# A change to a kernel

A Trainium2 kernel in raw Bass. Each change is traced through the code before it is run; then its result is given, and at the end why.

## The inputs

From the reference program:

~~~python
kernel_name = 'mk_seq_postln_d1_jaxref_r4_864b27'
_drawn_inputs = setup_inputs
def setup_inputs(seed: int=0):
    np.random.seed(seed)
    _w = jnp.asarray
    def _L0_attn_setup():
        import jax, jax.numpy as jnp
        import numpy as np
        B, L, DM = (4, 512, 256)
        key = jax.random.key(seed)
        ks = jax.random.split(key, 13)
        n = lambda k, shape, s=1.0: jax.random.normal(k, shape, dtype=jnp.float32) * s
        W_SCALE = 0.02
        K_SCALE = 0.02
        return {'u': n(ks[0], (B, L, DM)), 'Wq': n(ks[1], (DM, DM), W_SCALE), 'bq': n(ks[2], (DM,), W_SCALE), 'Wk': n(ks[3], (DM, DM), W_SCALE), 'bk': n(ks[4], (DM,), W_SCALE), 'Wv': n(ks[5], (DM, DM), W_SCALE), 'bv': n(ks[6], (DM,), W_SCALE), 'k_kernel': n(ks[7], (DM, L), K_SCALE), 'k_D': n(ks[8], (DM,)), 'ssm_kernel': n(ks[9], (DM, L), K_SCALE), 'D': n(ks[10], (DM,)), 'Wo': n(ks[11], (DM, DM), W_SCALE), 'bo': n(ks[12], (DM,), W_SCALE)}
    _L0_attn_in = _L0_attn_setup()
    def _L0_ffn_setup():
        import jax, jax.numpy as jnp
        import numpy as np
        import math
        BETA = 0.9
        THRESHOLD = 1.0
        NUM_STEPS = 5
        ALPHA = 2.0
        @jax.custom_vjp
        def spike_fn(u):
            return (u > 0).astype(u.dtype)
        def _spike_fwd(u):
            return (spike_fn(u), u)
        def _spike_bwd(u, g):
            s = jnp.pi / 2.0 * ALPHA * u
            return (g * (ALPHA / 2.0) / (1.0 + s * s),)
        spike_fn.defvjp(_spike_fwd, _spike_bwd)
        key = jax.random.key(seed)
        k1, k2, k3 = jax.random.split(key, 3)
        n_embd = 256
        x = jax.random.normal(k1, (4, 512, n_embd), dtype=jnp.float32)
        W_fc = jax.random.normal(k2, (4 * n_embd, n_embd), dtype=jnp.float32) / math.sqrt(n_embd)
        W_proj = jax.random.normal(k3, (n_embd, 4 * n_embd), dtype=jnp.float32) / math.sqrt(4 * n_embd)
        return {'x': x, 'W_fc': W_fc, 'W_proj': W_proj}
    _L0_ffn_in = _L0_ffn_setup()
    _d = {'L0_attn_u': _L0_attn_in['u'], 'L0_attn_Wq': _L0_attn_in['Wq'], 'L0_attn_bq': _L0_attn_in['bq'], 'L0_attn_Wk': _L0_attn_in['Wk'], 'L0_attn_bk': _L0_attn_in['bk'], 'L0_attn_Wv': _L0_attn_in['Wv'], 'L0_attn_bv': _L0_attn_in['bv'], 'L0_attn_k_kernel': _L0_attn_in['k_kernel'], 'L0_attn_k_D': _L0_attn_in['k_D'], 'L0_attn_ssm_kernel': _L0_attn_in['ssm_kernel'], 'L0_attn_D': _L0_attn_in['D'], 'L0_attn_Wo': _L0_attn_in['Wo'], 'L0_attn_bo': _L0_attn_in['bo'], 'L0_ffn_W_fc': _L0_ffn_in['W_fc'], 'L0_ffn_W_proj': _L0_ffn_in['W_proj']}
    _x0 = _d['L0_attn_u']
    _d['L0_attn_u'] = jax.random.normal(jax.random.fold_in(jax.random.key(seed), 1), (16, 512, 256), dtype=_x0.dtype)
    del _x0
    return _d
def setup_inputs(seed=0):
    import zlib
    import numpy as np
    out = dict(_drawn_inputs(seed))
    spreads = {}
    factors = {'L0_attn_bq': 8.0,
     'L0_attn_bk': 8.0,
     'L0_attn_bv': 8.0,
     'L0_attn_k_kernel': 5.25,
     'L0_attn_k_D': 2.704,
     'L0_attn_ssm_kernel': 5.227}
    for name, (base, spread) in spreads.items():
        noise = np.random.default_rng([zlib.crc32(name.encode()), seed]).standard_normal(out[name].shape)
        drawn = base * np.exp(spread * noise) if base else spread * noise
        out[name] = jnp.asarray(drawn.astype(out[name].dtype))
    for name, factor in factors.items():
        out[name] = (out[name] * factor).astype(out[name].dtype)
    return out
~~~

## The kernel

This version passes the check below. Parts that the changes do not touch are left out, as marked.

~~~python
from contextlib import ExitStack
import concourse.bass as bass
from concourse import mybir
ALU = mybir.AluOpType
ACT = mybir.ActivationFunctionType
F32 = mybir.dt.float32
F16 = mybir.dt.float16
BF16 = mybir.dt.bfloat16
I32 = mybir.dt.int32
AX = mybir.AxisListType
P = 128
B, L, D, F = 16, 512, 256, 1024
NI = L // P
DT = D // P
FT = F // P
TOK = B * L
COL = NI * B
CH = 32
NC = D // CH
G = 8
GPC = CH // G
NG = D // G
HG = G // 2
HP = P // 2
ROWS = P + D * 2 * L
NU = 8
UP = TOK // NU
EPS = 1e-5
X1S = 2.0 ** 10
cW, cK1, cK2, cF, cP, cH, cLK, cLV, cBK, cBV, cL1 = range(11)
NST = 11
# ... lines 32 to 34 left out
    def spikes(bits):
        y = np.array(bits, np.int32).view(np.float32)
        mem, n = np.float32(0.0), 0
        for _ in range(5):
            reset = one if mem > one else np.float32(0.0)
            mem = np.float32(np.float32(np.float32(beta * mem) + y) - reset)
            n += bool(mem > one)
        return n
# ... lines 43 to 53 left out
def build(nc, uT, u, wcat, wk_n, wv_n, bias, bo, k1, k2, kd1, kd2, woT, wf_n, wfT, wpT, out):
    theta = spike_thresholds()
    STAIRS = 2 * len(theta)
    w16_dram = nc.dram_tensor("w16_dram", [P, NC, 2, DT * 3 * CH], F16, kind="Internal").ap()
    kpad_dram = nc.dram_tensor("kpad_dram", [2, 2, ROWS], F16, kind="Internal").ap()
    with ExitStack() as ctx:
        def sb(name, shape, dt):
            return ctx.enter_context(nc.sbuf_tensor(name, shape, dt))
        def sem(name):
            return ctx.enter_context(nc.semaphore(name))
# ... lines 64 to 81 left out
        KB = 256
        arena = sb("arena", [P, 628 * KB // 4], F32)
        at = [0]
        def part(kb, shape, dt, pattern=None, **dims):
            a = arena[:, int(at[0]):int(at[0] + kb * KB)]
            at[0] += kb * KB
            if dt != F32:
                a = a.bitcast(dt)
            return a.rearrange(pattern, **dims) if pattern else a
# ... lines 91 to 97 left out
        causal = part(0.25, None, F16)
        zeros = part(0.25, None, F16)
        bias_b = part(3, None, F32, "p (c s d) -> p c s d", c=NC, s=3)
        T = part(6 * 8, None, F16, "p (k c a n) -> p k c a n", k=6, c=HG, a=2)
# ... lines 102 to 137 left out
        ps = ctx.enter_context(nc.psum_tensor("ps", [P, 8, 512], F32))
        PA = ps[:, 0:4, :]
        PC1 = ps[:, 4:6, :]
        PC2 = ps[:, 6:8, :]
        PT = ps[:, 0:2, :]
        PW = ps[:, 2:4, :]
        PH = ps[:, 4:6, :]
        PD = ps[:, 6:8, :]
# ... lines 146 to 154 left out
        u_hi, u_lo = sem("u_hi"), sem("u_lo")
        t_in = [sem(f"t_in{n}") for n in range(6)]
        t_zero = sem("t_zero")
        c1_masked, c2_masked = sem("c1_masked"), sem("c2_masked")
        c1_copied, c2_copied = sem("c1_copied"), sem("c2_copied")
        c1_half, c2_half = sem("c1_half"), sem("c2_half")
        w16_out = sem("w16_out")
# ... lines 162 to 182 left out
        GC = G * COL
        HC = HG * COL
        ust = qy[:, :].rearrange("p (t n) -> p t n", t=DT)
        def quarter_of(a, quarter):
            return a.rearrange("p (d i b) -> p b i d", d=CH, i=NI)[:, 4 * quarter:4 * quarter + 4]
        def dense(a):
            return a.rearrange("p (b i d) -> p b i d", b=4, i=NI)
        def group_of(s):
            return (s % GPC) * GC
        def shifted(slot):
            t = T[:, slot].rearrange("p c a n -> p (c a) n")
            return t[HP:P, :, HP:L], t[0:HP, :, 0:L - HP]
        PAIR = 2 * GPC
        def phase1(eng, step):
            with eng.Fori(0, NC // 2 - 1) as pair:
                for s in range(PAIR):
                    step(s, pair * PAIR, True)
            last = (NC // 2 - 1) * PAIR
            for s in range(PAIR):
                step(s, last, s < GPC)
        @block.sync
        def _(sp):
# ... lines 205 to 212 left out
            sp.wait_ge(kpad_out, 96)
            def load_windows(conv, half, g):
                row = HG * 2 * L
                first = kpad_dram[conv, 0, P + (2 * g + half) * row:]
                slot = 4 + half if conv else g % 2 * 2 + half
                sp.dma_start(T[0:HP, slot].rearrange("p c a n -> p (c a n)"),
                             bass.AP(first.tensor, first.offset, [[ROWS - HP // 2, 2], [-1, HP // 2], [1, row]])
                             ).then_inc(t_in[slot], 16)
            def load_w(chunk, r):
                sp.dma_start(wcur[:, r].rearrange("p a t x -> p (a t x)"),
                             w16_dram[:, bass.ds(chunk, 1)].rearrange("p c a x -> p (c a x)")
                             ).then_inc(ld_wcur[r], 16)
            for conv, g in ((0, 0), (0, 1), (1, 0)):
                for half in range(2):
                    load_windows(conv, half, g)
            sp.wait_ge(w16_out, 16)
            load_w(0, 0)
            load_w(1, 1)
            for s in range(NG):
                chunk = s // GPC + 2
                if s % GPC == 0 and chunk < NC:
                    sp.wait_ge(proj, GPC * (chunk - 1))
                    load_w(chunk, chunk % 2)
                if s + 2 < NG:
                    for half in range(2):
                        sp.wait_ge(c1_half, 2 * s + half + 1)
                        load_windows(0, half, s + 2)
                if s:
                    for half in range(2):
                        sp.wait_ge(c2_half, 2 * s + half - 1)
                        load_windows(1, half, s)
                if s == NG - GPC:
                    sp.wait_ge(proj, GPC * NC)
                    sp.dma_start(wf_nat, wf_n.rearrange("(t p) n -> p t n", p=P)).then_inc(ld_f, 16)
                if s == NG - GPC + 1:
                    sp.dma_start(wf_st, wfT.rearrange("(t p) n -> p t n", p=P)).then_inc(ld_f, 16)
                if s == NG - GPC + 2:
                    sp.dma_start(wp_st, wpT.rearrange("(t p) n -> p t n", p=P)).then_inc(ld_f, 16)
            sp.dma_start(wo, woT.rearrange("(t p) n -> p t n", p=P)).then_inc(ld_wo, 16)
            sp.dma_start(bo_b[:, 0:D], bo.partition_broadcast(P)).then_inc(ld_wo, 16)
            def load_u(b, r):
                sp.dma_start(ub[:, r], u[bass.ds(b * NI, NI)].rearrange("i p n -> p i n")).then_inc(ld_t[r], 16)
            def store(b, r):
                sp.wait_ge(ob_ready, b + 1)
                sp.dma_start(out[bass.ds(b * NI, NI)].rearrange("i p n -> p i n"), ob[:, r]).then_inc(stored[r], 16)
            load_u(0, 0)
            load_u(1, 1)
            with sp.Fori(0, B // 2 - 1) as pair:
                for r in range(2):
                    b = pair * 2 + r
                    sp.wait_ge(r_ready, b + 1)
                    load_u(b + 2, r)
                    store(b, r)
            store(B - 2, 0)
            store(B - 1, 1)
            for r in range(2):
                sp.wait_ge(stored[r], 16 * (B // 2))
        @block.scalar
        def _(act):
            for c, d in enumerate((kd1, kd2)):
                act.dma_start(kd_st[:, c], d.rearrange("(t p) -> p t", p=P),
                              allow_slow_non_contiguous=True).then_inc(ld_k, 16)
            act.dma_start(bias_b.rearrange("p c s d -> p (c s d)"), bias.partition_broadcast(P)).then_inc(ld_b, 16)
            act.wait_ge(scales1, 1)
            for c in range(2):
                nc.scalar.activation(ksplit[:, c, :, 0], k_st[:, c], ACT.Copy,
                                     scale=s1[:, cK1 + c:cK1 + c + 1]).then_inc(kpad_hi, 1)
            nc.scalar.activation(w16[:, :, 0], w_st, ACT.Copy, scale=s1[:, cW:cW + 1]).then_inc(w_hi, 1)
            act.wait_ge(kpad_lo, 2)
            act.wait_ge(kpad_hi, 2)
            act.wait_ge(kpad_zero, 1)
            for copy in range(2):
                for c in range(2):
                    act.dma_start(kpad_dram[c, copy, P:].rearrange("(t p n) -> p t n", p=P, t=DT),
                                  ksplit[:, c].rearrange("p t a n -> p t (a n)")).then_inc(kpad_out, 16)
                act.dma_start(kpad_dram[:, copy, 0:P], zeros[0:2, :]).then_inc(kpad_out, 16)
            act.wait_ge(w_lo, 1)
            act.wait_ge(w_hi, 1)
            act.dma_start(w16_dram, w16).then_inc(w16_out, 16)
            act.wait_ge(scales2, 1)
            act.wait_ge(w16_out, 16)
            for n in range(NU):
                nc.scalar.activation(u16[:, 0, :, n * UP:(n + 1) * UP], ust[:, :, n * UP:(n + 1) * UP], ACT.Copy,
                                     scale=s2[:, 0:1]).then_inc(u_hi, 1)
            def k_part(quarter, r, n):
                act.wait_ge(ktmp_ready, n + 1)
                nc.scalar.activation(quarter_of(k16[:, r, 0], quarter), dense(ktmp[:, quarter % 2]), ACT.Copy
                                     ).then_inc(k_hi, 1)
            def copy_windows(g):
                for half in range(2):
                    act.wait_ge(c2_masked, 2 * g + half + 1)
                    nc.scalar.activation(*shifted(4 + half), ACT.Copy).then_inc(c2_copied, 1)
            def step(s, base, more, first=False):
                act.wait_ge(kv_ready, base + s + 1)
                nc.scalar.activation(kv16[:, s % 2, 0], vbuf[:, s // GPC, group_of(s):group_of(s) + GC], ACT.Copy
                                     ).then_inc(kv_hi, 1)
                if not first:
                    copy_windows(base + s - 1)
                if more:
                    k_part(s % GPC, (s // GPC + 1) % 2, base + s + GPC)
            act.wait_ge(kpad_out, 96)
            act.wait_ge(w_lo, 1)
            for quarter in range(GPC):
                k_part(quarter, 0, quarter)
            for s in range(PAIR):
                step(s, 0, True, s == 0)
            with act.Fori(1, NC // 2 - 1) as pair:
                for s in range(PAIR):
                    step(s, pair * PAIR, True)
            for s in range(PAIR):
                step(s, NG - PAIR, s < GPC)
            act.wait_ge(ld_f, 48)
            for t in range(FT):
                nc.scalar.activation(junk[:, t * D:(t + 1) * D], wf_nat[:, t], ACT.Square,
                                     accum_out=tmp1[:, 8 + t:9 + t]).then_inc(squares, 1)
            copy_windows(NG - 1)
            act.wait_ge(scales3, 1)
            nc.scalar.activation(wf16[:, 0], wf_st, ACT.Copy, scale=s1[:, cF:cF + 1]).then_inc(f_hi, 1)
            nc.scalar.activation(wp16[:, 0], wp_st, ACT.Copy, scale=s1[:, cP:cP + 1]).then_inc(f_hi, 1)
            def y_turn(i):
                act.wait_ge(y_turned, i + 1)
                nc.scalar.activation(yT, PT, ACT.Copy).then_inc(yT_ready, 1)
            def norm(half, i, r):
                src, dst = (rb, x1[:, r]) if half == 0 else (x2, ob[:, r])
                act.wait_ge((nm_ready, nm2_ready)[half], i + 1)
                for j in range(NI):
                    last = nc.scalar.activation(dst[:, j], src[:, j], ACT.Identity, bias=nm[:, half, j:j + 1],
                                                scale=rs[:, half, j:j + 1])
                last.then_inc((x1_ready, ob_ready)[half], 1)
            def x_turn(i, r):
                act.wait_ge(x_turned, i + 1)
                nc.scalar.activation(x16[:, r, 0], PT, ACT.Copy, scale=X1S).then_inc(x_hi, 1)
            def hidden_relu(i, f):
                act.wait_ge(up_done, i * FT + f + 1)
                if not isinstance(i, int) or i >= 1:
                    act.wait_ge(hh_ready, i * FT + f - FT + 1)
                nc.scalar.activation(rl[:, f], PH[:, f % 2], ACT.Relu, scale=al[:, 4:5]).then_inc(rl_ready, 1)
            def hidden_hi(i, f):
                act.wait_ge(hh_ready, i * FT + f + 1)
                nc.scalar.activation(h16[:, 0, f], hh[:, f % 4], ACT.Copy).then_inc(h_hi, 1)
            def body(i, r, first, last):
                if not last:
                    y_turn(i + 1)
                if not first:
                    act.wait_ge(down_done, i * 2)
                for f in range(FT + 4):
                    if f < FT:
                        hidden_relu(i, f)
                    if f >= 4:
                        hidden_hi(i, f - 4)
                if not first:
                    act_store_wait(i, r)
                    norm(1, i - 1, 1 - r)
                if not last:
                    norm(0, i + 1, 1 - r)
                    x_turn(i + 1, 1 - r)
            def act_store_wait(i, r):
                if isinstance(i, int):
                    if i >= 3:
                        act.wait_ge(stored[1 - r], 16 * ((i - 1) // 2))
                elif r == 0:
                    act.wait_ge(stored[1], (i // 2 if False else stored_turn[0]) * 16)
                else:
                    act.wait_ge(stored[0], stored_turn[1] * 16)
            stored_turn = [0, 0]
            y_turn(0)
            norm(0, 0, 0)
            x_turn(0, 0)
            body(0, 0, True, False)
            body(1, 1, False, False)
            body(2, 0, False, False)
            with act.Fori(1, B // 2 - 1) as pair:
                stored_turn[1] = pair
                body(pair * 2 + 1, 1, False, False)
                stored_turn[0] = pair
                body(pair * 2 + 2, 0, False, False)
            body(B - 1, 1, False, True)
            act.wait_ge(stored[1], 16 * (B // 2 - 1))
            norm(1, B - 1, 1)
        @block.gpsimd
        def _(pool):
            nc.gpsimd.memset(ident[:, :], 0.0).then_inc(id_zero, 1)
            nc.gpsimd.memset(zeros, 0.0).then_inc(kpad_zero, 1)
            nc.gpsimd.memset(causal, 1.0).then_inc(id_zero, 1)
            nc.gpsimd.memset(half_neg[:, :], -0.5).then_inc(id_zero, 1)
            nc.gpsimd.memset(eps[:, :], EPS).then_inc(id_zero, 1)
            pool.wait_ge(id_zero, 4)
            nc.gpsimd.affine_select(out=ident[:, :], in_=ident[:, :], compare_op=ALU.not_equal, fill=1.0,
                                    base=0, pattern=[[-1, P]], channel_multiplier=1).then_inc(id_done, 1)
            nc.gpsimd.affine_select(out=causal, in_=causal, compare_op=ALU.is_ge, fill=0.0,
                                    base=0, pattern=[[1, P]], channel_multiplier=-1).then_inc(id_done, 1)
            pool.wait_ge(st_done, 1)
            nc.gpsimd.partition_all_reduce(gm[:, 0:NST], st[:, 0:NST], P, bass.bass_isa.ReduceOp.max
# ... lines 406 to 409 left out
            def k_part(quarter, r, n):
                pool.wait_ge(k_hi, n + 1)
                nc.gpsimd.tensor_tensor(quarter_of(k16[:, r, 1], quarter), dense(ktmp[:, quarter % 2]),
                                        quarter_of(k16[:, r, 0], quarter), ALU.subtract).then_inc(k_lo, 1)
            def step(s, base, more):
                pool.wait_ge(kv_hi, base + s + 1)
                nc.gpsimd.tensor_tensor(kv16[:, s % 2, 1], vbuf[:, s // GPC, group_of(s):group_of(s) + GC],
                                        kv16[:, s % 2, 0], ALU.subtract).then_inc(kv_lo, 1)
                if more:
                    k_part(s % GPC, (s // GPC + 1) % 2, base + s + GPC)
            for quarter in range(GPC):
                k_part(quarter, 0, quarter)
            phase1(pool, step)
            pool.wait_ge(st2_done, 1)
            nc.gpsimd.partition_all_reduce(gm[:, cF:cF + 3], st[:, cF:cF + 3], P, bass.bass_isa.ReduceOp.max
                                           ).then_inc(gm2_done, 1)
            ysrc = qy[:, :].rearrange("p (d i b) -> p i d b", d=D, i=NI)
            def gather(i, r):
                if not isinstance(i, int):
                    pool.wait_ge(y_turned, i - 1)
                nc.gpsimd.tensor_copy(yst[:, r], ysrc[:, :, :, bass.ds(i, 1)].rearrange("p i d b -> p i (d b)")
                                      ).then_inc(yst_ready, 1)
            def add_bo(i, r, nth):
                pool.wait_ge(ld_t[r], 16 * nth)
                nc.gpsimd.tensor_tensor(ub[:, r], ub[:, r],
                                        bo_b[:, 0:D].unsqueeze(1).to_broadcast([P, NI, D]), ALU.add
                                        ).then_inc(ub_ready, 1)
            def h_part(i, f):
                pool.wait_ge(h_hi, i * FT + f + 1)
                nc.gpsimd.tensor_tensor(h16[:, 1, f], hh[:, f % 4], h16[:, 0, f], ALU.subtract).then_inc(h_lo, 1)
            def root(half, i):
                pool.wait_ge((r_ready, x2_ready)[half], i + 1)
                nc.gpsimd.tensor_tensor(ve[:, half], mv[:, half, :, 1], eps[:, :], ALU.add
                                        ).then_inc(ve_ready[half], 1)
                pool.wait_ge(ve_ready[half], i + 1)
                nc.gpsimd.tensor_tensor(rs[:, half], ve[:, half], half_neg[:, :], ALU.pow
                                        ).then_inc((rs_ready, rs2_ready)[half], 1)
            pool.wait_ge(ld_wo, 32)
            add_bo(0, 0, 1)
            pool.wait_ge(y_ready, NG)
            gather(0, 0)
            gather(1, 1)
            root(0, 0)
            add_bo(1, 1, 1)
            def body(i, r, nth, left):
                for f in range(FT):
                    h_part(i, f)
                if left:
                    root(0, i + 1)
                if left > 1:
                    gather(i + 2, r)
                    add_bo(i + 2, r, nth)
                root(1, i)
            with pool.Fori(0, B // 2 - 1) as pair:
                body(pair * 2, 0, pair + 2, 2)
                body(pair * 2 + 1, 1, pair + 2, 2)
            body(B - 2, 0, 0, 1)
            body(B - 1, 1, 0, 0)
        @block.tensor
        def _(pe):
            def project(quarter, r, n, pieces=None):
                if pieces is not None:
                    pe.wait_ge(u_lo, pieces)
                if not isinstance(n, int) or n >= 1:
                    pe.wait_ge(proj_read, n)
                for b in range(4 * quarter, 4 * quarter + 4):
# ... lines 476 to 485 left out
                last.then_inc(proj, 1)
            def convolve(conv, out, data, s, nth, done):
                for half in range(2):
                    pe.wait_ge((c1_copied, c2_copied)[conv], 2 * nth + half - 1)
                    for c in range(HG):
                        ch = half * HG + c
                        k = 0
                        for delta in range(NI):
# ... lines 494 to 505 left out
            def conv1(s, g, k_ready):
                pe.wait_ge(k_lo, k_ready)
                if not isinstance(g, int) or g >= 2:
                    pe.wait_ge(kv_ready, g - 1)
                convolve(0, PC1[:, s % 2], lambda a, ch: k16[:, s // GPC, a,
                                                             group_of(s) + ch * COL:group_of(s) + (ch + 1) * COL],
                         s, g + 1, c1_half)
            def conv2(s, g):
                pe.wait_ge(kv_lo, g + 1)
                if not isinstance(g, int) or g >= 2:
                    pe.wait_ge(y_ready, g - 1)
                convolve(1, PC2[:, s % 2], lambda a, ch: kv16[:, s % 2, a, ch * COL:(ch + 1) * COL],
                         s, g + 1, c2_half)
            def step(s, base, more, first=False):
                g = base + s
                conv1(s, g, base + (s // GPC + 1) * GPC)
                if more:
                    if s % GPC == 0:
                        pe.wait_ge(ld_wcur[(s // GPC + 1) % 2], (chunk_reg[0] + s // GPC + 1) * 16)
                    project(s % GPC, (s // GPC + 1) % 2, g + GPC)
                if not first:
                    conv2((s - 1) % PAIR, g - 1)
# ... lines 528 to 538 left out
            def turn(src, done):
                for i in range(NI):
                    for t in range(DT):
                        last = nc.tensor.transpose(PT[:, t, i * P:(i + 1) * P], src[:, i, t * P:(t + 1) * P],
                                                   ident[:, :])
                last.then_inc(done, 1)
            def turn_y(i, r):
                pe.wait_ge(yst_ready, i + 1)
                if not isinstance(i, int) or i >= 1:
                    pe.wait_ge(x_lo, i)
                    pe.wait_ge(x_hi, i)
                turn(yst[:, r], y_turned)
            def project_out(i):
                pe.wait_ge(yT_ready, i + 1)
                if not isinstance(i, int) or i >= 1:
                    pe.wait_ge(r_ready, i)
                for j in range(NI):
                    for t in range(DT):
                        last = nc.tensor.matmul(PW[:, j // 2, (j % 2) * D:(j % 2 + 1) * D], yT[:, t, j * P:(j + 1) * P],
                                                wo[:, t], start=(t == 0), stop=(t == DT - 1))
                last.then_inc(wo_done, 1)
            def turn_x(i, r):
                pe.wait_ge(x1_ready, i + 1)
                turn(x1[:, r], x_turned)
            def up(i, r):
                pe.wait_ge(x_hi, i + 1)
                pe.wait_ge(x_lo, i + 1)
                for f in range(FT):
                    if not (isinstance(i, int) and i == 0 and f < 2):
                        pe.wait_ge(rl_ready, i * FT + f - 1)
                    k = 0
# ... lines 570 to 574 left out
                    last.then_inc(up_done, 1)
            def down_part(i, j, f, h, w, first, last):
                return nc.tensor.matmul(PD[:, j // 2, (j % 2) * D:(j % 2 + 1) * D],
                                        h16[:, h, f, j * P:(j + 1) * P], wp16[:, w, f], start=first, stop=last)
            def down_first(i):
                if not isinstance(i, int) or i >= 1:
                    pe.wait_ge(stair, i * STAIRS)
                for f in range(FT):
                    pe.wait_ge(h_hi, i * FT + f + 1)
                    for j in (0, 2):
                        for w in range(2):
                            down_part(i, j, f, 0, w, f == 0 and w == 0, False)
                for f in range(FT):
                    pe.wait_ge(h_lo, i * FT + f + 1)
                    for j in (0, 2):
                        down_part(i, j, f, 1, 0, False, f == FT - 1)
            def down(i, j):
                for f in range(FT):
                    for h, w in ((0, 0), (0, 1), (1, 0)):
                        last = down_part(i, j, f, h, w, f == 0 and (h, w) == (0, 0), f == FT - 1 and h == 1)
                last.then_inc(down_done, 1)
            def body(i, r, last):
                if not last:
                    turn_y(i + 1, 1 - r)
                up(i, r)
                if not last:
                    project_out(i + 1)
                down_first(i)
                down(i, 1)
                if not last:
                    turn_x(i + 1, 1 - r)
                down(i, 3)
# ... lines 607 to 612 left out
            pe.wait_ge(f_hi, 2)
            body(0, 0, False)
            with pe.Fori(0, B // 2 - 1) as pair:
                body(pair * 2 + 1, 1, False)
                body(pair * 2 + 2, 0, False)
            body(B - 1, 1, True)
        @block.vector
        def _(dve):
            links = [0]
            def link(ins):
                links[0] += 1
                ins.then_inc(vlink, 1)
                dve.wait_ge(vlink, links[0])
            def pow2(dst, inv, src, tmp):
                link(nc.vector.tensor_scalar(tmp, src, 1e-12, None, ALU.max))
                link(nc.vector.tensor_scalar(tmp.bitcast(I32), tmp.bitcast(I32), 0x7F800000, None, ALU.bitwise_and))
                link(nc.vector.tensor_scalar(dst.bitcast(I32), tmp.bitcast(I32), -1.0, float(268 << 23),
                                             ALU.mult, ALU.add))
                link(nc.vector.tensor_scalar(inv.bitcast(I32), dst.bitcast(I32), -1.0, float(254 << 23),
                                             ALU.mult, ALU.add))
            nc.vector.memset(T[HP:P].rearrange("p k c a n -> p (k c a) n")[:, :, 0:HP], 0.0).then_inc(t_zero, 1)
            link(nc.vector.memset(st[:, :], 0.0))
            dve.wait_ge(ld_k, 64)
# ... lines 636 to 638 left out
            def max_abs(dst, src, axis=AX.XY):
                link(nc.vector.tensor_reduce(dst, src, axis, ALU.max, apply_absolute_value=True))
            def max_of_row_sums(col, src, n):
                link(nc.vector.tensor_reduce(tmp1[:, 0:n], src, AX.X, ALU.add, apply_absolute_value=True))
                max_abs(st[:, col:col + 1], tmp1[:, 0:n], AX.X)
            for c in range(2):
# ... lines 645 to 658 left out
            for c in range(2):
                dve.wait_ge(kpad_hi, c + 1)
                nc.vector.scalar_tensor_tensor(ksplit[:, c, :, 1], k_st[:, c], s1[:, cK1 + c:cK1 + c + 1],
                                               ksplit[:, c, :, 0], ALU.mult, ALU.subtract).then_inc(kpad_lo, 1)
            for n in range(NU):
                dve.wait_ge(ld_u[n], 16)
                max_abs(um[:, n:n + 1], ust[:, :, n * UP:(n + 1) * UP])
                if n == 0:
                    dve.wait_ge(w_hi, 1)
                    nc.vector.scalar_tensor_tensor(w16[:, :, 1], w_st, s1[:, cW:cW + 1], w16[:, :, 0],
                                                   ALU.mult, ALU.subtract).then_inc(w_lo, 1)
            nc.vector.tensor_reduce(um[:, NU:NU + 1], um[:, 0:NU], AX.X, ALU.max).then_inc(um_done, 1)
            dve.wait_ge(gu_done, 1)
            link(nc.vector.tensor_copy(m2[:, 0:1], gu[:, :]))
            link(nc.vector.tensor_scalar(tmp1[:, 0:1], gu[:, :], gm[:, cLV:cLV + 1], gm[:, cBV:cBV + 1],
                                         ALU.mult, ALU.add))
            link(nc.vector.tensor_scalar(m2[:, 1:2], gu[:, :], gm[:, cLK:cLK + 1], gm[:, cBK:cBK + 1],
                                         ALU.mult, ALU.add))
            link(nc.vector.tensor_scalar(m2[:, 2:3], m2[:, 1:2], gm[:, cL1:cL1 + 1], tmp1[:, 0:1],
                                         ALU.mult, ALU.mult))
            pow2(s2[:, :], i2[:, :], m2[:, 0:3], tmp1[:, 0:3])
            uw = al[:, 1:2]
            link(nc.vector.tensor_tensor(uw, i2[:, 0:1], i1[:, cW:cW + 1], ALU.mult))
            nc.vector.tensor_tensor(al[:, 0:1], uw, s2[:, 1:2], ALU.mult)
            link(nc.vector.tensor_scalar(tmp1[:, 0:1], s2[:, 2:3], i2[:, 1:2], i1[:, cK1:cK1 + 1], ALU.mult, ALU.mult))
            link(nc.vector.tensor_tensor(al[:, 2:3], tmp1[:, 0:1], uw, ALU.mult))
            nc.vector.tensor_scalar(al[:, 3:4], i2[:, 2:3], i1[:, cK2:cK2 + 1], uw, ALU.mult, ALU.mult)
            nc.vector.tensor_scalar(bias_b[:, :, 1:3], bias_b[:, :, 1:3], s2[:, 0:1], s1[:, cW:cW + 1],
                                    ALU.mult, ALU.mult)
            nc.vector.tensor_scalar(bias_b[:, :, 0], bias_b[:, :, 0], s2[:, 1:2], None, ALU.mult
                                    ).then_inc(scales2, 1)
            dve.wait_ge(scales2, 1)
            def split_u(n):
                dve.wait_ge(u_hi, n + 1)
                cols = slice(n * UP, (n + 1) * UP)
                nc.vector.scalar_tensor_tensor(u16[:, 1, :, cols], ust[:, :, cols], s2[:, 0:1], u16[:, 0, :, cols],
                                               ALU.mult, ALU.subtract).then_inc(u_lo, 1)
            def read_projection(quarter, r, n, chunk):
                dve.wait_ge(proj, n + 1)
                if not isinstance(n, int) or n >= 2:
                    dve.wait_ge(k_lo, n - 1)
                tiles = PA.rearrange("p b (i x) -> p (b i) x", i=NI)
                kt = ktmp[:, quarter % 2].rearrange("p (m d) -> p m d", d=CH)
                for s, dst in ((0, kt), (1, quarter_of(vbuf[:, r], quarter)),
                               (2, quarter_of(qy[:, bass.ds(chunk * CH * COL, CH * COL)], quarter))):
                    bb = bias_b[:, bass.ds(chunk, 1), s].to_broadcast([P, 4 * NI, CH])
                    src = tiles[:, :, s * CH:(s + 1) * CH]
                    if s == 0:
                        nc.vector.scalar_tensor_tensor(dst, src, al[:, 0:1], bb, ALU.mult, ALU.add
                                                       ).then_inc(ktmp_ready, 1)
                    else:
                        last = nc.vector.tensor_tensor(dst, src.rearrange("p (b i) d -> p b i d", i=NI),
                                                       bb.rearrange("p (b i) d -> p b i d", i=NI), ALU.add)
                last.then_inc(proj_read, 1)
            dve.wait_ge(id_done, 2)
            dve.wait_ge(t_zero, 1)
            for quarter in range(GPC):
                for n in range(quarter * NU // GPC, (quarter + 1) * NU // GPC):
                    split_u(n)
                if quarter == 0:
                    dve.wait_ge(u_lo, 2)
                if quarter:
                    read_projection(quarter - 1, 0, quarter - 1, 0)
            read_projection(GPC - 1, 0, GPC - 1, 0)
            def times_v(s, g, n):
                dve.wait_ge(c1_half, 2 * g + 2)
                dve.wait_ge(proj_read, n)
                v = vbuf[:, s // GPC, group_of(s):group_of(s) + GC]
                nc.vector.scalar_tensor_tensor(v, PC1[:, s % 2], al[:, 2:3], v, ALU.mult, ALU.mult
                                               ).then_inc(kv_ready, 1)
            def times_q(s, g):
                dve.wait_ge(c2_half, 2 * g + 2)
                q = qy[:, bass.ds(g * GC, GC)]
                nc.vector.scalar_tensor_tensor(q, PC2[:, s % 2], al[:, 3:4], q, ALU.mult, ALU.mult
                                               ).then_inc(y_ready, 1)
            def mask(conv, s, g, half):
                slot = 4 + half if conv else s % 2 * 2 + half
                dve.wait_ge(t_in[slot], 16 * (g + 1) if conv else 8 * (g - s % 2) + 16)
                tri = T[0:HP, slot].rearrange("p c a n -> p (c a) n")[:, :, 0:HP]
                nc.vector.tensor_tensor(tri, tri, causal[0:HP, 0:HP].unsqueeze(1).to_broadcast([HP, 2 * HG, HP]),
                                        ALU.mult).then_inc((c1_masked, c2_masked)[conv], 1)
            def windows1(s, g):
                for half in range(2):
                    mask(0, s, g, half)
                for half in range(2):
                    dve.wait_ge(c1_masked, 2 * g + half + 1)
                    nc.vector.tensor_copy(*shifted(s % 2 * 2 + half)).then_inc(c1_copied, 1)
            def windows2(s, g):
                for half in range(2):
                    mask(1, s, g, half)
            def step(s, base, more, chunk, first=False):
                g = base + s
                if not (first and s < 2):
                    times_q((s - 2) % PAIR, g - 2)
                if not (isinstance(base, int) and g == NG - 1):
                    windows1((s + 1) % PAIR, g + 1)
                times_v(s, g, base + (s // GPC + 1) * GPC)
                if not (first and s == 0):
                    windows2(s, g - 1)
                if more:
                    if s % GPC == 0 and not (first and s == 0):
                        dve.wait_ge(kv_lo, g)
                    read_projection(s % GPC, (s // GPC + 1) % 2, g + GPC, chunk + s // GPC + 1)
            windows1(0, 0)
            for s in range(PAIR):
                step(s, 0, True, 0, True)
            with dve.Fori(1, NC // 2 - 1) as pair:
                for s in range(PAIR):
                    step(s, pair * PAIR, True, pair * 2)
            for s in range(PAIR):
                step(s, NG - PAIR, s < GPC, NC - 2)
            dve.wait_ge(ld_f, 48)
            max_abs(st[:, cF:cF + 1], wf_st)
            max_abs(st[:, cP:cP + 1], wp_st)
            dve.wait_ge(squares, FT)
            max_abs(tmp1[:, 0:1], tmp1[:, 8:16], AX.X)
            nc.vector.tensor_scalar(st[:, cH:cH + 1], tmp1[:, 0:1], float(D) * 1.001, None, ALU.mult
                                    ).then_inc(st2_done, 1)
            windows2(0, NG - 1)
            times_q(PAIR - 2, NG - 2)
            dve.wait_ge(gm2_done, 1)
            pow2(s1[:, 3:6], i1[:, 3:6], gm[:, 3:6], tmp1[:, 0:3])
            b32 = srh[:, :].bitcast(I32)
            link(nc.vector.tensor_scalar(b32, s1[:, cH:cH + 1].bitcast(I32), 1, None, ALU.logical_shift_right))
            link(nc.vector.tensor_scalar(b32, b32, float(127 << 22), None, ALU.add))
            link(nc.vector.tensor_scalar(b32, b32, 0x7F800000, None, ALU.bitwise_and))
            link(nc.vector.tensor_scalar(al[:, 4:5], srh[:, :], i1[:, cF:cF + 1], 1.0 / X1S, ALU.mult, ALU.mult))
            link(nc.vector.tensor_scalar(tmp1[:, 0:1], srh[:, :], srh[:, :], s1[:, cP:cP + 1], ALU.mult, ALU.mult))
            for n, edge in enumerate(theta):
                last = nc.vector.tensor_scalar(th[:, n:n + 1], tmp1[:, 0:1], edge, None, ALU.mult)
            last.then_inc(scales3, 1)
            dve.wait_ge(f_hi, 1)
            nc.vector.scalar_tensor_tensor(wf16[:, 1], wf_st, s1[:, cF:cF + 1], wf16[:, 0],
                                           ALU.mult, ALU.subtract).then_inc(f_lo, 1)
            dve.wait_ge(f_hi, 2)
            nc.vector.scalar_tensor_tensor(wp16[:, 1], wp_st, s1[:, cP:cP + 1], wp16[:, 0],
                                           ALU.mult, ALU.subtract).then_inc(f_lo, 1)
            times_q(PAIR - 1, NG - 1)
            def norm_factors(half, i, src):
                dve.wait_ge((sum_ready, sum2_ready)[half], i + 1)
                for j in range(NI):
                    last = nc.vector.bn_stats(bst[:, half, j], src[:, j])
                last.then_inc(moments[half], 1)
                dve.wait_ge(moments[half], i + 1)
                nc.vector.memset(cell[:, half:half + 1], 0.0)
                for j in range(NI):
                    last = nc.vector.bn_aggr(mv[:, half, j], bst[:, half, j])
                last.then_inc((r_ready, x2_ready)[half], 1)
            def norm_shift(half, i):
                dve.wait_ge((rs_ready, rs2_ready)[half], i + 1)
                nc.vector.scalar_tensor_tensor(nm[:, half], mv[:, half, :, 0], -1.0, rs[:, half], ALU.mult, ALU.mult
                                               ).then_inc((nm_ready, nm2_ready)[half], 1)
            def first_sum(i, r):
                dve.wait_ge(wo_done, i + 1)
                dve.wait_ge(ub_ready, i + 1)
                if not isinstance(i, int) or i >= 1:
                    dve.wait_ge(x1_ready, i)
                nc.vector.tensor_tensor(rb.rearrange("p i n -> p (i n)"), PW.rearrange("p a n -> p (a n)"),
                                        ub[:, r].rearrange("p i n -> p (i n)"), ALU.add).then_inc(sum_ready, 1)
                norm_factors(0, i, rb)
                norm_shift(0, i)
            def split_x(i, r):
                dve.wait_ge(x_hi, i + 1)
                nc.vector.scalar_tensor_tensor(x16[:, r, 1], PT, X1S, x16[:, r, 0], ALU.mult, ALU.subtract
                                               ).then_inc(x_lo, 1)
            def square(i, f):
                dve.wait_ge(rl_ready, i * FT + f + 1)
                if not (isinstance(i, int) and i == 0 and f < 4):
                    dve.wait_ge(h_lo, i * FT + f - 3)
                nc.vector.tensor_tensor(hh[:, f % 4], rl[:, f], rl[:, f], ALU.mult).then_inc(hh_ready, 1)
            def spikes(i, half):
                dve.wait_ge(down_done, i * 2 + half + 1)
                y, c = PD[:, half], cnt[:, half * 512:(half + 1) * 512]
                for n in range(len(theta)):
                    if n == 0:
                        ins = nc.vector.tensor_scalar(c, y, th[:, 0:1], None, ALU.is_gt)
                    else:
                        dve.wait_ge(stair, i * STAIRS + half * len(theta) + n)
                        ins = nc.vector.scalar_tensor_tensor(c, y, th[:, n:n + 1], c, ALU.is_gt, ALU.add)
                    ins.then_inc(stair, 1)
            def second_sum(i, r, first):
                dve.wait_ge(stair, i * STAIRS + STAIRS)
                if not first:
                    dve.wait_ge(ob_ready, i)
                nc.vector.scalar_tensor_tensor(x2.rearrange("p i n -> p (i n)"), cnt, 1.0 / len(theta),
                                               x1[:, r].rearrange("p i n -> p (i n)"), ALU.mult, ALU.add
                                               ).then_inc(sum2_ready, 1)
                norm_factors(1, i, x2)
            first_sum(0, 0)
            split_x(0, 0)
            def body(i, r, first, last):
                for f in range(FT):
                    square(i, f)
                    if f == 0 and not first:
                        norm_shift(1, i - 1)
                if not last:
                    first_sum(i + 1, 1 - r)
                spikes(i, 0)
                if not last:
                    split_x(i + 1, 1 - r)
                spikes(i, 1)
                second_sum(i, r, first)
            body(0, 0, True, False)
            with dve.Fori(0, B // 2 - 1) as pair:
                body(pair * 2 + 1, 1, False, False)
                body(pair * 2 + 2, 0, False, False)
            body(B - 1, 1, False, True)
            norm_shift(1, B - 1)
def kernel(**inputs):
    import numpy as np
    import concourse.bacc as bacc
    from concourse.bass_utils import run_bass_kernel_spmd
    f = {k[3:]: np.asarray(v) for k, v in inputs.items()}
    u = np.ascontiguousarray(f["attn_u"]).reshape(B * NI, P, D)
    wk, wv, wq = f["attn_Wk"], f["attn_Wv"], f["attn_Wq"]
    wcat = np.stack([w.T.reshape(D, NC, CH) for w in (wk, wv, wq)], axis=2)
    wcat = wcat.reshape(DT, P, NC, 3 * CH).transpose(1, 2, 0, 3).reshape(P, NC, DT * 3 * CH)
    bias = np.stack([f[n].reshape(NC, CH) for n in ("attn_bk", "attn_bv", "attn_bq")], axis=1).reshape(3 * D)
    arrays = {
        "uT": u.reshape(TOK, D).T, "u": u, "wcat": wcat, "wk_n": wk, "wv_n": wv, "bias": bias, "bo": f["attn_bo"],
        "k1": f["attn_k_kernel"], "k2": f["attn_ssm_kernel"], "kd1": f["attn_k_D"], "kd2": f["attn_D"],
        "woT": f["attn_Wo"].T, "wf_n": f["ffn_W_fc"], "wfT": f["ffn_W_fc"].T, "wpT": f["ffn_W_proj"].T,
    }
    nc = bacc.Bacc("TRN2", target_bir_lowering=False, num_devices=1, dynamic_dma_scratch_size=1024)
    ins, args = {}, []
    for name, a in arrays.items():
        ins[f"in_{name}"] = np.ascontiguousarray(a)
        args.append(nc.dram_tensor(f"in_{name}", a.shape, mybir.dt.from_np(a.dtype), kind="ExternalInput").ap())
    args.append(nc.dram_tensor("out", (B * NI, P, D), F32, kind="ExternalOutput").ap())
# ... lines 888 to 891 left out
~~~

## The check

Each version is built for the chip and then run in the instruction-level simulator with its race detector on. The run must end, and the outputs must be finite and agree with the reference within bounds. A version can fail by a data race, a semaphore race, a deadlock, NaN or inf, wrong values, a read of memory that it has not written, or a refusal by the build. The simulator fills memory that was never written with NaN and refuses most reads of bytes that still belong to an earlier tile.

## Change 1, to the kernel above

~~~diff
--- before.py
+++ after.py
@@ -298,25 +298,27 @@
                 act.wait_ge(ktmp_ready, n + 1)
                 nc.scalar.activation(quarter_of(k16[:, r, 0], quarter), dense(ktmp[:, quarter % 2]), ACT.Copy
                                      ).then_inc(k_hi, 1)
-            def copy_windows(g):
-                for half in range(2):
-                    act.wait_ge(c2_masked, 2 * g + half + 1)
-                    nc.scalar.activation(*shifted(4 + half), ACT.Copy).then_inc(c2_copied, 1)
-            def step(s, base, more, first=False):
+            def copy_windows(s, g, half):
+                act.wait_ge(c1_masked, 2 * g + half + 1)
+                nc.scalar.activation(*shifted(s % 2 * 2 + half), ACT.Copy).then_inc(c1_copied, 1)
+            def step(s, base, more):
+                windows = not (isinstance(base, int) and base + s == NG - 1)
+                if windows:
+                    copy_windows(s + 1, base + s + 1, 0)
                 act.wait_ge(kv_ready, base + s + 1)
                 nc.scalar.activation(kv16[:, s % 2, 0], vbuf[:, s // GPC, group_of(s):group_of(s) + GC], ACT.Copy
                                      ).then_inc(kv_hi, 1)
-                if not first:
-                    copy_windows(base + s - 1)
+                if windows:
+                    copy_windows(s + 1, base + s + 1, 1)
                 if more:
                     k_part(s % GPC, (s // GPC + 1) % 2, base + s + GPC)
             act.wait_ge(kpad_out, 96)
             act.wait_ge(w_lo, 1)
+            copy_windows(0, 0, 0)
+            copy_windows(0, 0, 1)
             for quarter in range(GPC):
                 k_part(quarter, 0, quarter)
-            for s in range(PAIR):
-                step(s, 0, True, s == 0)
-            with act.Fori(1, NC // 2 - 1) as pair:
+            with act.Fori(0, NC // 2 - 1) as pair:
                 for s in range(PAIR):
                     step(s, pair * PAIR, True)
             for s in range(PAIR):
@@ -325,7 +327,6 @@
             for t in range(FT):
                 nc.scalar.activation(junk[:, t * D:(t + 1) * D], wf_nat[:, t], ACT.Square,
                                      accum_out=tmp1[:, 8 + t:9 + t]).then_inc(squares, 1)
-            copy_windows(NG - 1)
             act.wait_ge(scales3, 1)
             nc.scalar.activation(wf16[:, 0], wf_st, ACT.Copy, scale=s1[:, cF:cF + 1]).then_inc(f_hi, 1)
             nc.scalar.activation(wp16[:, 0], wp_st, ACT.Copy, scale=s1[:, cP:cP + 1]).then_inc(f_hi, 1)
@@ -710,8 +711,24 @@
                         last = nc.vector.tensor_tensor(dst, src.rearrange("p (b i) d -> p b i d", i=NI),
                                                        bb.rearrange("p (b i) d -> p b i d", i=NI), ALU.add)
                 last.then_inc(proj_read, 1)
+            def mask(conv, s, g, half):
+                slot = 4 + half if conv else s % 2 * 2 + half
+                dve.wait_ge(t_in[slot], 16 * (g + 1) if conv else 8 * (g - s % 2) + 16)
+                tri = T[0:HP, slot].rearrange("p c a n -> p (c a) n")[:, :, 0:HP]
+                nc.vector.tensor_tensor(tri, tri, causal[0:HP, 0:HP].unsqueeze(1).to_broadcast([HP, 2 * HG, HP]),
+                                        ALU.mult).then_inc((c1_masked, c2_masked)[conv], 1)
+            def windows1(s, g):
+                for half in range(2):
+                    mask(0, s, g, half)
+            def windows2(s, g):
+                for half in range(2):
+                    mask(1, s, g, half)
+                for half in range(2):
+                    dve.wait_ge(c2_masked, 2 * g + half + 1)
+                    nc.vector.tensor_copy(*shifted(4 + half)).then_inc(c2_copied, 1)
             dve.wait_ge(id_done, 2)
             dve.wait_ge(t_zero, 1)
+            windows1(0, 0)
             for quarter in range(GPC):
                 for n in range(quarter * NU // GPC, (quarter + 1) * NU // GPC):
                     split_u(n)
@@ -731,21 +748,6 @@
                 q = qy[:, bass.ds(g * GC, GC)]
                 nc.vector.scalar_tensor_tensor(q, PC2[:, s % 2], al[:, 3:4], q, ALU.mult, ALU.mult
                                                ).then_inc(y_ready, 1)
-            def mask(conv, s, g, half):
-                slot = 4 + half if conv else s % 2 * 2 + half
-                dve.wait_ge(t_in[slot], 16 * (g + 1) if conv else 8 * (g - s % 2) + 16)
-                tri = T[0:HP, slot].rearrange("p c a n -> p (c a) n")[:, :, 0:HP]
-                nc.vector.tensor_tensor(tri, tri, causal[0:HP, 0:HP].unsqueeze(1).to_broadcast([HP, 2 * HG, HP]),
-                                        ALU.mult).then_inc((c1_masked, c2_masked)[conv], 1)
-            def windows1(s, g):
-                for half in range(2):
-                    mask(0, s, g, half)
-                for half in range(2):
-                    dve.wait_ge(c1_masked, 2 * g + half + 1)
-                    nc.vector.tensor_copy(*shifted(s % 2 * 2 + half)).then_inc(c1_copied, 1)
-            def windows2(s, g):
-                for half in range(2):
-                    mask(1, s, g, half)
             def step(s, base, more, chunk, first=False):
                 g = base + s
                 if not (first and s < 2):
@@ -759,7 +761,6 @@
                     if s % GPC == 0 and not (first and s == 0):
                         dve.wait_ge(kv_lo, g)
                     read_projection(s % GPC, (s // GPC + 1) % 2, g + GPC, chunk + s // GPC + 1)
-            windows1(0, 0)
             for s in range(PAIR):
                 step(s, 0, True, 0, True)
             with dve.Fori(1, NC // 2 - 1) as pair:
~~~

### Trace

1. Hunks, in order.
 - ACT `copy_windows` now waits on `c1_masked`, copies slots 0 to 3 and increments `c1_copied`. Before, it handled slots 4 and 5 with the c2 semaphores.
 - ACT `step` copies window g+1: half 0 before the `kv_ready` wait, half 1 after the kv16 write. Window 0 is copied in a prelude, and the loop becomes `Fori(0, NC // 2 - 1)`.
 - The trailing `copy_windows(NG - 1)` on ACT goes.
 - DVE `mask`, `windows1` and `windows2` move up. `windows1` only masks. `windows2` masks and then copies slots 4 and 5, incrementing `c2_copied`.
 - `windows1(0, 0)` moves before the `split_u` loop.

2. Constants. D=256 and G=8 give NG=32. CH=32 gives NC=8 and GPC=4, so PAIR=8. ACT's loop has 3 trips with bases 0, 8, 16, followed by an integer tail with base 24. That is 32 steps, as on DVE.

3. Do the counts of `c1_copied` match? The prelude gives 2 (window 0). Step g adds two for window g+1, for g=0..30. `windows = not (isinstance(base, int) and base + s == NG - 1)` stops only at g=31. In the loop, base is an expression, so windows stays true, with a maximum g there of 23. The total is 64. PE waits for `2 * nth + half - 1` with nth=g+1, that is 2g+half+1: at g=0, 1 and 2; at g=16, 33 and 34; at g=31, 63 and 64. Each is reached by precisely that window's copy. The counts agree.

4. Do the slots agree? ACT passes s+1 up to 8, and `s % 2 * 2 + half` gives slot 0 or 1 for 8. DVE uses `(s + 1) % PAIR` = 0, the same slot. SP loads by `g % 2 * 2 + half`, and the bases are even, so parity matches. For g=31, s+1=7 selects slots 2 and 3, right for an odd window.

5. The c2 side. `windows2(s, g-1)` runs at steps 1 to 31 for windows 0 to 30, then `windows2(0, NG - 1)` runs for 31. Each call adds two to `c2_masked` and two to `c2_copied`. The local wait `2 * g + half + 1` comes after both masks of that window. PE's conv2(31) wants 63 and 64, given by the last call. Removing ACT's trailing call therefore leaves no wait unmet.

6. Same-engine hazard: does the DVE copy read a tri that the preceding mask has not yet landed? The Trainium skill's VectorE page states that the drain alone does not make a same-engine read-after-write safe, and that a semaphore does. `dve.wait_ge(c2_masked, 2 * g + half + 1)` is that semaphore, attached to the mask. The step closes.

7. Data ordering of the ACT copy. It reads T[0:64] columns 0 to 447 of the slot, written by SP's DMA and partly by the mask. DVE waits on `t_in[slot]` before masking; ACT waits on the mask's completion. The DMA value is 8*(g - s%2)+16: 16 for g=0 and 1, 32 for g=2, and 256 for g=31 (16 loads per slot). The full count is awaited every time, so the copy sees all landed bytes.

8. Write-after-read on T[64:128]. ACT's copy of window g+1 overwrites what conv1(g-1) read. SP reloads that slot only after `sp.wait_ge(c1_half, 2 * s + half + 1)` with s=g-1. The chain is conv1(g-1), DMA, t_in, mask, `c1_masked`, ACT. For slots 4 and 5 the chain is conv2(g-1), `c2_half`, DMA, t_in, DVE. Both are ordered.

9. Zero columns: PE also reads T[64:128] columns 0 to 63, from the early memset. ACT writes only `:, HP:L`, so the bytes are disjoint. `dve.wait_ge(t_zero, 1)` precedes the moved `windows1(0, 0)`, so the order reaches PE through `c1_masked` and `c1_copied`. `causal` is likewise covered by `id_done` 2, and Pool's affine selects wait on nothing from later phases.

10. Start-up: is there a cycle? DVE's `windows1(0, 0)` needs t_in[0] and t_in[1], loaded by SP after `kpad_out` 96. ACT issues those DMAs before its u16 loop, after waits on `kpad_lo`, `kpad_hi` and `kpad_zero` only. DVE reaches this point after `scales2`, so nothing there needs ACT's prelude. ACT then finishes u16 without DVE's split (its u_hi increments are ahead of the prelude), copies window 0, and goes on to k_part(0), needing `ktmp_ready` 1. DVE's read_projection(2) needs `k_lo` 1, from Pool's k_part(0) behind ACT's k_part(0), which is free by then. No cycle.

11. First trips. ACT step 0 needs c1_masked 3: DVE step 0 does no times_q and masks window 1, already loaded. conv1(0) has c1_copied 2 and k_lo 4. times_v(0) gives kv_ready 1; ACT makes kv16, copies half 1, then k_part(4) needs read_projection(4) in DVE step 0. PE's project(4) precedes it and conv2 is skipped. Step 1: DVE masks window 2 after conv1(0), times_v(1) after conv1(1) with c1_copied 4 from ACT step 0, then windows2 copies window 0, so PE's conv2(0) can start.

12. Middle trip, g=16. DVE times_q(14) needs conv2(14), in PE step 15, whose c2_copied is from DVE step 15 and whose kv_lo 15 is from Pool step 14. windows1(17) needs SP's load after conv1(15). times_v(16) needs conv1(16), whose second half was copied in ACT step 15 after kv_ready 16 (DVE step 15). windows2(15) needs the load after conv2(14). read_projection(20) needs k_lo 19, from Pool step 14's k_part(18). ACT step 16 needs only DVE steps up to 16. SP at s=15 loads 17 before waiting on conv2(14). Every dependence points backwards.

13. Tail. At g=31 DVE masks no conv1 window; ACT waits kv_ready 32 only. DVE then waits `squares`, which ACT now issues with no copy in between. windows2(0, 31) needs SP's load after conv2(30), whose c2_copied 62 comes from DVE step 31. conv2(31) then runs, and times_q(31) follows. No cycle.

14. Does moving ACT's copy disturb kv16 reuse? ACT writes kv16[s % 2] after kv_ready g+1, and times_v(g) follows times_q(g-2), which waited on conv2(g-2). The protection lies in that wait, which remains.

15. Aliases. ACT now writes T[64:128] earlier, and not ordered after the first projections. Some arena allocations are left out. T's lower half is already filled by SP in that window, and SP's writes are not ordered after the projections either, so no printed line makes the upper half shared. Part of `convolve` is also left out; the printed wait on the copied semaphore is intact.

16. Legality: both ops are fp16 SBUF copies from partitions 0-63 to 64-127, one input each; only the engines swap. The mask's two SBUF inputs both start at partition 0, so the quadrant hazard does not arise.

17. Weighing: no fault was found. The riskiest new access is ACT's copy into slots 0 to 3 of T ahead of the kv_ready wait; it is closed by `act.wait_ge(c1_masked, 2 * g + half + 1)`, behind the t_in and c1_half chain. The remaining doubt is the unseen arena layout. The forecast is a pass.

Verdict before the run: it passes the check (chance of passing: 90 in 100).

### Result

The version passed the check.

## Why change 1 passed

A near version deadlocked:

~~~text
DeadlockException: Deadlock detected!
simulate(): machine quiescent with 53 timeline(s) still parked — deadlock:
  core 0 I-1092: parked on SemWait { wait: SyncWait { sync_type: semaphore, id: 154, ant_name: Some("kv_hi"), wait_mode: sem_ge_reg, wait_value: None, wait_reg: Some("Pool_tmp_1089") }, receive_overhead_ns: 35 }
  core 0 I-218: parked on SemWait { wait: SyncWait { sync_type: semaphore, id: 143, ant_name: Some("c1_half"), wait_mode: sem_ge_imm, wait_value: Some(35), wait_reg: None }, receive_overhead_ns: 0 }
[cut]
~~~

From that version to this one:

~~~diff
--- before.py
+++ after.py
@@ -319,5 +319,5 @@
             for quarter in range(GPC):
                 k_part(quarter, 0, quarter)
-            with act.Fori(0, NC // 2 - 2) as pair:
+            with act.Fori(0, NC // 2 - 1) as pair:
                 for s in range(PAIR):
                     step(s, pair * PAIR, True)
~~~

The easiest break is the count that moves window copies to ACT. PE's `convolve` needs `c1_copied` at `2 * nth + half - 1`, so conv1 of window g needs 2g+1, then 2g+2. ACT supplies two for window 0 and two per step for windows 1 to 31. That takes steps 0 to 30 of the 32, since step 31 copies no window: `act.Fori(0, NC // 2 - 1)` gives bases 0, 8 and 16, and the tail gives 24. The total is 64, which conv1(31) needs. Each copy waits on `c1_masked`, whose mask follows the full load count.

The near version's `NC // 2 - 2` drops base 16. After base 8, ACT has made 2 + 16*2 = 34 increments, and its tail then waits for `c1_masked` 2*25+1 = 51. DVE can mask only through window 18, which is 38. conv1(17) needs `c1_copied` 35, so it never starts.

The message fits. The wait for `c1_half` 35 is SP's at s=17, half 0. The Pool `kv_hi` wait is likely for 17, as ACT has made 16; its register value is not printed. The rule comes from the code: every engine must run the same 32 steps, because the semaphore values are absolute.

On a chip. No chip run of this version is shown, and a pass in the simulator leaves that open.

The trace in hindsight. The forecast was right. Steps 2 and 3 decided it: 3 trips plus the tail make 32 steps, and 64 increments of `c1_copied`. Steps 7 and 8 close the data order. Step 10 is false where it says "after waits on kpad_lo, kpad_hi and kpad_zero only": ACT first waits on `act.wait_ge(scales1, 1)`. The conclusion stands in the run, which ended. Step 15 rested on the left-out arena layout and step 3 on the partly left-out `convolve`; the result settles both for the simulator only.

To carry over. When a handshake moves to another engine and its loop is rewritten, count that engine's steps over loop and tail against its partners'. With absolute semaphore values, one skipped trip leaves the producer waiting ahead of its consumer if its tail then waits for its partners' counts, as ACT's does for `c1_masked` 51.
